# Gated sigmoid attention over pixels, then a truncated Fourier convolution

A Trainium2 kernel in Tile, and a series of changes to it. Each change is traced through the code, then its result is given.

The kernel keeps each pair of samples as a `[P, N]` tile of 128 channel rows and normalizes it with `bn_stats` and small averaging matmuls. For each 512-query block, `energies` fills six PSUM banks per burst with float32r matmuls of split high and low parts, ScalarE applies the sigmoid, and `attend` accumulates the values into `acc` on TensorE. The first pair's Fourier layer is cut into steps that `place` spreads through the second pair's attention loop, and the second pair's Fourier layer runs afterwards with eight PSUM banks. DRAM tile `ad` rearranges data between the forward width and height transforms, and `vd` between the mixing and the inverse height transform. Semaphores derived from tile accesses order engines and DMAs, tags with a fixed number of slots bound the buffers, and `issue_after` fixes the issue order of some VectorE steps.

## The reference

~~~python
import numpy as np
import jax
import jax.numpy as jnp
def _softmax(x, axis=-1):
    return jax.nn.softmax(x, axis=axis)
def _gelu(x):
    return jax.nn.gelu(x, approximate=True)
def _silu(x):
    return jax.nn.silu(x)
def _sigmoid(x):
    return jax.nn.sigmoid(x)
def _layernorm(x, axis=-1, eps=1e-5):
    m = jnp.mean(x, axis=axis, keepdims=True)
    v = jnp.var(x, axis=axis, keepdims=True)
    return (x - m) / jnp.sqrt(v + eps)
def _scatter_add(tgt, idx, src, axis=0):
    return tgt.at[idx].add(src)
def _segment_sum(src, seg, n):
    return jax.ops.segment_sum(src, seg, n)
kernel_name = 'mk_conv_preact_d2_conv_nchw64_e1c7c7'
def setup_inputs(seed: int = 0):
    np.random.seed(seed)
    _w = jnp.asarray
    def _rec_inputs():
        import jax
        import jax.numpy as jnp
        _gk = jax.random.key(seed)
        x = -0.0006537 + 1.001 * jax.random.normal(jax.random.fold_in(_gk, 1), (4, 64, 96, 96), jnp.float32)
        return x
    x = _rec_inputs()
    def _L0_conv_setup():
        import jax, jax.numpy as jnp
        import numpy as np
        key = jax.random.key(seed)
        ks = jax.random.split(key, 10)
        B, C, H, W = (4, 64, 96, 96)
        C8 = C // 8
        R = C // 16
        s = 0.05
        return {'x': jax.random.normal(ks[0], (B, C, H, W), dtype=jnp.float32), 'wq': jax.random.normal(ks[1], (C8, C), dtype=jnp.float32) * s, 'bq': jnp.zeros((C8,), dtype=jnp.float32), 'wk': jax.random.normal(ks[2], (C8, C), dtype=jnp.float32) * s, 'bk': jnp.zeros((C8,), dtype=jnp.float32), 'wv': jax.random.normal(ks[3], (C, C), dtype=jnp.float32) * s, 'bv': jnp.zeros((C,), dtype=jnp.float32), 'ca_w1': jax.random.normal(ks[4], (R, C), dtype=jnp.float32) * s, 'ca_w2': jax.random.normal(ks[5], (C, R), dtype=jnp.float32) * s}
    _L0_conv_all = _L0_conv_setup()
    _L0_conv_in = {k: v for k, v in _L0_conv_all.items() if k in ('wq', 'bq', 'wk', 'bk', 'wv', 'bv', 'ca_w1', 'ca_w2', )}
    del _L0_conv_all
    def _L1_conv_setup():
        import jax, jax.numpy as jnp
        import numpy as np
        key = jax.random.key(seed)
        ks = jax.random.split(key, 5)
        B, C_in, C_out, H, W, k = (16, 64, 64, 256, 256, 16)
        scale = 1.0 / (C_in * C_out)
        return {'u': jax.random.normal(ks[0], (B, C_in, H, W), dtype=jnp.float32), 'W_pos_re': scale * jax.random.normal(ks[1], (C_in, C_out, k, k), dtype=jnp.float32), 'W_pos_im': scale * jax.random.normal(ks[2], (C_in, C_out, k, k), dtype=jnp.float32), 'W_neg_re': scale * jax.random.normal(ks[3], (C_in, C_out, k, k), dtype=jnp.float32), 'W_neg_im': scale * jax.random.normal(ks[4], (C_in, C_out, k, k), dtype=jnp.float32)}
    _L1_conv_all = _L1_conv_setup()
    _L1_conv_in = {k: v for k, v in _L1_conv_all.items() if k in ('W_pos_re', 'W_pos_im', 'W_neg_re', 'W_neg_im', )}
    del _L1_conv_all
    return {
        "x": x,
        "L0_conv_wq": _L0_conv_in["wq"],
        "L0_conv_bq": _L0_conv_in["bq"],
        "L0_conv_wk": _L0_conv_in["wk"],
        "L0_conv_bk": _L0_conv_in["bk"],
        "L0_conv_wv": _L0_conv_in["wv"],
        "L0_conv_bv": _L0_conv_in["bv"],
        "L0_conv_ca_w1": _L0_conv_in["ca_w1"],
        "L0_conv_ca_w2": _L0_conv_in["ca_w2"],
        "L1_conv_W_pos_re": _L1_conv_in["W_pos_re"],
        "L1_conv_W_pos_im": _L1_conv_in["W_pos_im"],
        "L1_conv_W_neg_re": _L1_conv_in["W_neg_re"],
        "L1_conv_W_neg_im": _L1_conv_in["W_neg_im"],
    }
def reference(x, L0_conv_wq, L0_conv_bq, L0_conv_wk, L0_conv_bk, L0_conv_wv, L0_conv_bv, L0_conv_ca_w1, L0_conv_ca_w2, L1_conv_W_pos_re, L1_conv_W_pos_im, L1_conv_W_neg_re, L1_conv_W_neg_im):
    import jax
    import jax.numpy as jnp
    def _L0_conv_ref(x, wq, bq, wk, bk, wv, bv, ca_w1, ca_w2):
        import jax, jax.numpy as jnp
        import numpy as np
        B, C, H, W = x.shape
        N = H * W
        q = jnp.einsum('bchw,oc->bohw', x, wq) + bq[None, :, None, None]
        k = jnp.einsum('bchw,oc->bohw', x, wk) + bk[None, :, None, None]
        v = jnp.einsum('bchw,oc->bohw', x, wv) + bv[None, :, None, None]
        Q = q.reshape(B, -1, N)
        K = k.reshape(B, -1, N)
        V = v.reshape(B, C, N)
        energy = jnp.einsum('bcn,bcm->bnm', Q, K)
        att = jax.nn.sigmoid(energy)
        out = jnp.einsum('bcm,bnm->bcn', V, att).reshape(B, C, H, W)
        out = out + x
        avg = out.mean(axis=(2, 3))
        mx = out.max(axis=(2, 3))
        def mlp(f):
            h = jax.nn.relu(jnp.einsum('bc,rc->br', f, ca_w1))
            return jnp.einsum('br,cr->bc', h, ca_w2)
        scale = jax.nn.sigmoid(mlp(avg) + mlp(mx))
        return out * scale[:, :, None, None]
    def _L1_conv_ref(u, W_pos_re, W_pos_im, W_neg_re, W_neg_im):
        import jax, jax.numpy as jnp
        import numpy as np
        B, C_in, H, W = u.shape
        C_out = W_pos_re.shape[1]
        k = W_pos_re.shape[2]
        W_half = W // 2 + 1
        k_h = min(k, H // 2)
        k_w = min(k, W_half)
        R_pos = (W_pos_re + 1j * W_pos_im)[:, :, :k_h, :k_w]
        R_neg = (W_neg_re + 1j * W_neg_im)[:, :, :k_h, :k_w]
        u_hat = jnp.fft.rfft2(u, norm='ortho')
        top = jnp.einsum('bchw,cohw->bohw', u_hat[:, :, :k_h, :k_w], R_pos)
        bot = jnp.einsum('bchw,cohw->bohw', u_hat[:, :, H - k_h:, :k_w], R_neg)
        v_hat = jnp.zeros((B, C_out, H, W_half), dtype=u_hat.dtype)
        v_hat = v_hat.at[:, :, :k_h, :k_w].set(top)
        v_hat = v_hat.at[:, :, H - k_h:, :k_w].set(bot)
        return jnp.fft.irfft2(v_hat, s=(H, W), norm='ortho')
    def _gn(v, G=32, eps=1e-5):
        B_, C_, H_, W_ = v.shape
        g = v.reshape(B_, G, C_ // G, H_, W_)
        m = jnp.mean(g, axis=(2, 3, 4), keepdims=True)
        s = jnp.var(g, axis=(2, 3, 4), keepdims=True)
        return ((g - m) / jnp.sqrt(s + eps)).reshape(v.shape)
    def _ln_c(v, eps=1e-6):
        m = jnp.mean(v, axis=1, keepdims=True)
        s = jnp.var(v, axis=1, keepdims=True)
        return (v - m) / jnp.sqrt(s + eps)
    def _ln_t(v, eps=1e-5):
        m = jnp.mean(v, axis=-1, keepdims=True)
        s = jnp.var(v, axis=-1, keepdims=True)
        return (v - m) / jnp.sqrt(s + eps)
    def _to_tokens(v):
        B_, C_, H_, W_ = v.shape
        return v.reshape(B_, C_, H_ * W_).transpose(0, 2, 1)
    def _from_tokens(t, like):
        B_, C_, H_, W_ = like.shape
        return t.transpose(0, 2, 1).reshape(B_, C_, H_, W_)
    x = x + _L0_conv_ref(_gn(x), L0_conv_wq, L0_conv_bq, L0_conv_wk, L0_conv_bk, L0_conv_wv, L0_conv_bv, L0_conv_ca_w1, L0_conv_ca_w2)
    x = x + _L1_conv_ref(_gn(x), L1_conv_W_pos_re, L1_conv_W_pos_im, L1_conv_W_neg_re, L1_conv_W_neg_im)
    return x
~~~

## The kernel

This version passes the check below.

~~~python
from contextlib import ExitStack
import concourse.bass as bass
import concourse.tile as tile
from concourse import mybir
from concourse._compat import with_exitstack
F32 = mybir.dt.float32
F32R = mybir.dt.float32r
AF = mybir.ActivationFunctionType
ALU = mybir.AluOpType
AX = mybir.AxisListType
PSUM = bass.MemoryType.PSUM
P = 128
B, C, H, W = 4, 64, 96, 96
N = H * W
NPAIR = B // 2
C8 = C // 8
R = C // 16
KW = 16
KH = 32
NB = 512
NBLK = N // NB
NCH = N // P
BURST = 6
PART = 3
BURSTS = 2 * NCH // BURST
U = KH * KW * 6
UPAD = 26
STRIP = 8 * W
NSTRIP = N // STRIP
GN_EPS = 1e-5
FIRST = {"wq": P, "wk": P, "wv": P, "pav": P, "bq": 1, "bk": 1, "low": 2, "nhalf": 1, "bv": P}
SECOND = {"w1": 2 * R, "w2": P, "ident": P, "fw": 2 * KW, "fh": 4 * KH, "gh": H, "gw": 4 * W}
PLACE, _at = {}, 0
for _name, _n in {**FIRST, **SECOND}.items():
    PLACE[_name] = slice(_at, _at + _n)
    _at += _n
NCONST = _at
NFIRST = sum(FIRST.values())
@with_exitstack
def tile_kernel(ctx: ExitStack, tc: tile.TileContext, x, cst, spec, out):
    nc = tc.nc
    xf = x.rearrange("b c h w -> (b c) (h w)")
    outf = out.rearrange("b c h w -> (b c) (h w)")
    const = ctx.enter_context(tc.tile_pool(name="const", bufs=1))
    xpool = ctx.enter_context(tc.tile_pool(name="xpool", bufs=1))
    small = ctx.enter_context(tc.tile_pool(name="small", bufs=2))
    work = ctx.enter_context(tc.tile_pool(name="work", bufs=1))
    dram = ctx.enter_context(tc.tile_pool(name="dram", bufs=1, space=bass.MemoryType.DRAM))
    cs = const.tile([P, NCONST], F32, tag="cs", name="cs")
    nc.scalar.dma_start(cs[:, :NFIRST], cst[:, :NFIRST])
    xs = []
    for p in range(NPAIR):
        xt = xpool.tile([P, N], F32, tag=f"x{p}", name=f"x{p}")
        for s in range(9):
            cols = bass.ts(s, N // 9)
            queue = nc.scalar if p == 0 and s % 3 == 1 else nc.sync
            queue.dma_start(xt[:, cols], xf[bass.ts(p, P), cols])
        xs.append(xt)
    nc.scalar.dma_start(cs[:, NFIRST:], cst[:, NFIRST:])
    def named(name, rows=P):
        return cs[:rows, PLACE[name]]
    pav, nhalf, low_sb, ident = named("pav"), named("nhalf"), named("low"), named("ident")
    turn = [0]
    def evacuate(dst, src):
        turn[0] ^= 1
        if turn[0]:
            nc.vector.tensor_copy(dst, src)
        else:
            nc.scalar.copy(dst, src)
    def group_stats(stats, bank, name):
        mv = small.tile([P, 2], F32, tag="mv", name=f"mv_{name}")
        mr = small.tile([P, 2], F32, tag=f"mr_{name}", name=f"mr_{name}")
        t = small.tile([P, 1], F32, tag="t", name=f"t_{name}")
        def first():
            nc.vector.bn_aggr(mv, stats.rearrange("p s k -> p (s k)"))
        def second():
            pm = bank(f"pm_{name}")
            nc.tensor.matmul(pm[:, 0:1], pav, mv[:, 0:1], start=True, stop=True)
            nc.vector.tensor_copy(mr[:, 0:1], pm[:, 0:1])
            d = small.tile([P, 1], F32, tag="d", name=f"d_{name}")
            nc.vector.tensor_tensor(d, mv[:, 0:1], mr[:, 0:1], ALU.subtract)
            nc.vector.scalar_tensor_tensor(t, d, d, mv[:, 1:2], ALU.mult, ALU.add)
        def third():
            pv = bank(f"pv_{name}")
            nc.tensor.matmul(pv[:, 0:1], pav, t, start=True, stop=True)
            ve = small.tile([P, 1], F32, tag="ve", name=f"ve_{name}")
            nc.vector.tensor_scalar(ve, pv[:, 0:1], GN_EPS, None, ALU.add)
            nc.gpsimd.tensor_tensor(mr[:, 1:2], ve, nhalf, ALU.pow)
        return mr, [first, second, third]
    def normalize(dst, src, mr):
        nc.vector.tensor_scalar(dst, src, mr[:, 0:1], mr[:, 1:2], ALU.subtract, ALU.mult)
    class Layer1:
        def __init__(self, p, gate, bank, move, queues):
            self.p, self.gate, self.bank, self.move = p, gate, bank, move
            self.queues = queues
            self.stats = small.tile([P, 2 * NSTRIP, 6], F32, tag="stats1", name=f"stats1_{p}")
            self.xts = {}
            self.ad = dram.tile([H, 2 * KW, P], F32, tag=f"ad{p}", name=f"ad_{p}")
            self.ah = None
            self.vt = None
            self.vd = dram.tile([6, KH, KW * C], F32, tag=f"vd{p}", name=f"vd_{p}")
            self.outs = {}
        def result(self, s, old, load=True):
            p, cols = self.p, bass.ts(s, STRIP)
            if load:
                nc.sync.dma_start(old, xf[bass.ts(p, P), cols])
            nc.vector.scalar_tensor_tensor(xs[p][:, cols], xs[p][:, cols], self.gate, old,
                                           ALU.mult, ALU.add)
            for i in (2 * s, 2 * s + 1):
                nc.vector.bn_stats(self.stats[:, i, :], xs[p][:, bass.ts(i, STRIP // 2)])
        def stats_steps(self):
            p = self.p
            mr, steps = group_stats(self.stats, self.bank, f"l1_{p}")
            self.rs = small.tile([P, 3, 2], F32, tag="rs", name=f"rs_{p}")
            def spread():
                pr = self.bank(f"pr_{p}")
                for b in range(2):
                    for part in range(2):
                        nc.tensor.matmul(pr[bass.ts(part, C), bass.ts(b, 2)],
                                         ident[:, bass.ts(b, C)], mr, start=True, stop=True)
                v = pr[:, :4].rearrange("q (b t) -> q t b", t=2)
                m = small.tile([P, 2], F32, tag="m", name=f"m_{p}")
                nc.vector.tensor_scalar(m, v[:, 0, :], float(-H), None, ALU.mult)
                nc.vector.tensor_copy(self.rs[:, 0, :], v[:, 1, :])
                nc.vector.tensor_scalar(self.rs[:, 1, :], v[:, 1, :], -1.0, None, ALU.mult)
                nc.vector.tensor_tensor(self.rs[:, 2, :], m, self.rs[:, 0, :], ALU.mult)
            return steps + [spread]
        def transposes(self, r):
            pt = self.bank(f"pt_{self.p}_{r}")
            for i in range(4):
                nc.tensor.transpose(pt[:W, bass.ts(i, P)], xs[self.p][:, bass.ts(4 * r + i, W)],
                                    ident)
            self.xts[r] = work.tile([W, NB], F32, tag="xT", bufs=5, name=f"xT_{self.p}_{r}")
            self.move(self.xts[r], pt[:W, :])
        def along_w(self, m):
            pa = self.bank(f"pa_{self.p}_{m}")
            for g in range(4):
                nc.tensor.matmul(pa[bass.ts(g, 2 * KW), :], named("fw", W), self.xts[4 * m + g],
                                 start=True, stop=True)
            ae = work.tile([P, NB], F32, tag="ae", bufs=2, name=f"ae_{self.p}_{m}")
            self.move(ae, pa)
            if self.ah is None:
                self.ah = work.tile([P, 2 * KW * P], F32, tag="ah", name=f"ah_{self.p}")
            for g in range(4):
                self.queues[0].dma_start(
                    self.ad[16 * m + 4 * g:16 * m + 4 * g + 4].rearrange("i k c -> k i c"),
                    ae[bass.ts(g, 2 * KW), :].rearrange("k (i c) -> k i c", c=P))
            rows = bass.ts(m, 16)
            self.queues[0].dma_start(self.ah[rows, :], self.ad[rows].rearrange("h k c -> h (k c)"))
        def along_h(self, i):
            b, half = i // 2, i % 2
            ah = self.ah.rearrange("h (s k b c) -> h s k b c", k=KW, b=2, c=C)
            u = self.ut[:, :U].rearrange("q (h k s b) -> q h k s b", k=KW, s=3, b=2)
            if i == 0:
                nc.vector.memset(self.ut[:, U:], 0.0)
            pu = self.bank(f"pu_{self.p}_{i}")
            fh = named("fh", H)
            for k in range(KW // 2):
                for s in range(2):
                    for part in range(2):
                        first = KH * (2 - s - part)
                        nc.tensor.matmul(pu[bass.ts(part, C), bass.ts(k, 2 * KH)],
                                         ah[:H, s, half * (KW // 2) + k, b, :],
                                         fh[:, first:first + 2 * KH],
                                         start=(s == 0), stop=(s == 1))
            v = pu.rearrange("q (k s h) -> q k s h", s=2, h=KH)
            ks = bass.ts(half, KW // 2)
            nc.vector.tensor_scalar(u[:, :, ks, 1:3, b].rearrange("q h k s -> q k s h"), v,
                                    self.rs[:, 0, b:b + 1], None, ALU.mult)
            nc.vector.tensor_scalar(u[:, :, ks, 0, b].rearrange("q h k -> q k h"),
                                    v[:, :, 1, :], self.rs[:, 1, b:b + 1], None, ALU.mult)
        def constant_mode(self):
            for rows, slot, op in ((slice(0, C), 1, ALU.add), (slice(C, P), 2, ALU.add),
                                   (slice(C, P), 0, ALU.subtract)):
                at = self.ut[rows, 2 * slot:2 * slot + 2]
                nc.vector.tensor_tensor(at, at, self.rs[rows, 2, :], op)
        def weights(self, q):
            for g in range(4):
                nc.sync.dma_start(self.wts[4 * q + g], spec[4 * q + g])
        def mix(self, q, half):
            if self.vt is None:
                self.vt = work.tile([P, 2, KW, C], F32, tag="ah", name=f"vt_{self.p}")
            pv = self.bank(f"pv_{self.p}_{q}_{half}")
            for k in range(KW // 2):
                kw = half * (KW // 2) + k
                for g in range(4):
                    at = ((4 * q + g) * KW + kw) * 6
                    nc.tensor.matmul(pv[bass.ts(g, 32), bass.ts(k, C)], self.ut[:, at:at + 32],
                                     self.wts[4 * q + g][:, bass.ts(kw, C)],
                                     start=True, stop=True)
            vm = self.vms[q]
            self.move(vm[:, bass.ts(half, NB)], pv)
            if half == 0:
                return
            for g in range(4):
                self.queues[g % 2].dma_start(self.vd[:, 4 * q + g, :], vm[32 * g:32 * g + 6, :])
            if q % 4 == 3:
                rows = slice(4 * q - 12, 4 * q + 4)
                vd = self.vd.rearrange("(s b) h m -> b h s m", b=2)
                for b in range(2):
                    for part in range(2):
                        to = 64 * b + 32 * part
                        self.queues[part].dma_start(
                            self.vt[to + rows.start:to + rows.stop, :, :, :].rearrange(
                                "h e k o -> h e (k o)"),
                            vd[b, rows, 1 - part:3 - part, :])
        def back_h(self, which):
            HQ = H // 4
            pz = [self.bank(f"pz_{self.p}_{b}_{m}") for b, m in which]
            for i in range(16):
                for j in range(4):
                    for n, (b, m) in enumerate(which):
                        rows = bass.ts(b, 2 * KH)
                        nc.tensor.matmul(
                            pz[n][bass.ts(j, 2 * KW), bass.ts(i, HQ)],
                            self.vt[rows, :, :, 16 * m + i].rearrange("q e k -> q (e k)"),
                            cs[rows, PLACE["gh"]][:, bass.ts(j, HQ)], start=True, stop=True)
            for n, (b, m) in enumerate(which):
                at = C * b + 16 * m
                self.move(self.z[:, :, at:at + 16].rearrange("q h m -> q m h"),
                          pz[n][:, :16 * HQ].rearrange("q (m h) -> q m h", h=HQ))
        def back_w(self, i, x1d):
            s = i // 2
            cols = bass.ts(s, STRIP)
            if i % 2 == 0:
                self.old = work.tile([P, STRIP], F32, tag="old", bufs=2, name=f"x1_{self.p}_{s}")
                nc.sync.dma_start(self.old, x1d[:, cols])
            py = self.bank(f"py_{self.p}_{i}")
            nc.tensor.matmul(py[:, :4 * W], self.z[:, i, :], named("gw"), start=True, stop=True)
            o = self.old[:, bass.ts(i % 2, 4 * W)]
            nc.vector.tensor_tensor(o, py[:, :4 * W], o, ALU.add)
            if i % 2:
                nc.sync.dma_start(outf[bass.ts(self.p, P), cols], self.old)
    with tc.tile_pool(name="kv", bufs=1) as kvp, \
            tc.tile_pool(name="q", bufs=2) as qp, \
            tc.tile_pool(name="att", bufs=2) as attp, \
            tc.tile_pool(name="ps_s", bufs=1, space=PSUM) as ps_s, \
            tc.tile_pool(name="ps_a", bufs=2, space=PSUM) as ps_a:
        eb = [ps_s.tile([P, PART, NB], F32, tag=f"e{i}", name=f"e{i}") for i in range(2)]
        kT = kvp.tile([P, NCH // 2, P], F32R, tag="kT", name="kT")
        vT = kvp.tile([P, NCH, P], F32, tag="vT", name="vT")
        def bank_a(name):
            return ps_a.tile([P, NB], F32, tag="a", name=name)
        def halves(src, bias, name):
            u = qp.tile([P, NB], F32, tag="full", name=f"full_{name}", bufs=1)
            h = qp.tile([P, NB], F32R, tag="high", name=f"high_{name}")
            nc.vector.tensor_scalar(u, src, bias, None, ALU.add)
            nc.vector.tensor_copy(h, u)
            return u, h
        mark = [None]
        def low_or_high(dst, u, h, is_low):
            mark[0] = nc.vector.scalar_tensor_tensor(dst, h.bitcast(F32), is_low, u,
                                                     ALU.mult, ALU.add)
        def later(step):
            with tc.issue_after(mark[0].ins):
                step()
        def keys(p, s):
            pp = bank_a(f"pk_{p}_{s}")
            nc.tensor.matmul(pp, named("wk"), xs[p][:, bass.ts(s, NB)], start=True, stop=True)
            ku, kh = halves(pp, named("bk"), f"k_{p}_{s}")
            for e in range(2):
                rows = slice(64 * e, 64 * e + 64)
                of_e = [t[rows, :].rearrange("p (a e m) -> p a e m", e=2, m=P)[:, :, e, :]
                        for t in (ku, kh)]
                low_or_high(kT[rows, 2 * s:2 * s + 2, :], *of_e, low_sb[rows, 1:2])
        def values_of(p, s):
            pp = bank_a(f"pv_{p}_{s}")
            for i in range(4):
                nc.tensor.matmul(pp[:, bass.ts(i, P)], xs[p][:, bass.ts(4 * s + i, P)],
                                 named("wv"), start=True, stop=True)
            nc.vector.tensor_tensor(
                vT[:, 4 * s:4 * s + 4, :], pp.rearrange("p (i m) -> p i m", m=P),
                named("bv").unsqueeze(1).to_broadcast([P, 4, P]), ALU.add)
        def queries(p, n):
            pq = bank_a(f"pq_{p}_{n}")
            nc.tensor.matmul(pq, named("wq"), xs[p][:, bass.ts(n, NB)], start=True, stop=True)
            qu, qh = halves(pq, named("bq"), f"q_{p}_{n}")
            q = qp.tile([P, NB], F32R, tag="q", name=f"q_{p}_{n}")
            low_or_high(q, qu, qh, low_sb[:, 0:1])
            return q
        def energies(p, n, g, q):
            for i in range(BURST):
                t = BURST * g + i
                r = 32 * (t % 4)
                nc.tensor.matmul(eb[i // PART][:, i % PART, :], kT[r:r + 32, t // 4, :],
                                 q[r:r + 32, :], start=True, stop=True)
            at = attp.tile([P, BURST, NB], F32, tag="att", name=f"at_{p}_{n}_{g}")
            for h in range(BURST // PART):
                nc.scalar.activation(at[:, bass.ts(h, PART), :], eb[h], AF.Sigmoid)
            return at
        def attend(acc, g, at):
            for i in range(BURST):
                j, b = (BURST * g + i) // 2, i % 2
                half = slice(b * C, (b + 1) * C)
                nc.tensor.matmul(acc[half, :], vT[:, j, half], at[:, i, :],
                                 start=(j == 0), stop=(j == NCH - 1))
        def stats_of(p):
            stats = small.tile([P, NBLK, 6], F32, tag="stats", name=f"stats0_{p}")
            mr, steps = group_stats(stats, bank_a, f"l0_{p}")
            each = [lambda s=s: nc.vector.bn_stats(stats[:, s, :], xs[p][:, bass.ts(s, NB)])
                    for s in range(NBLK)]
            norm = [lambda s=s: normalize(xs[p][:, bass.ts(s, NB)], xs[p][:, bass.ts(s, NB)], mr)
                    for s in range(NBLK)]
            return each + steps, norm
        sums = [small.tile([P, NBLK], F32, tag=f"sums{p}", name=f"sums_{p}") for p in range(2)]
        maxs = [small.tile([P, NBLK], F32, tag=f"maxs{p}", name=f"maxs_{p}") for p in range(2)]
        def after(p):
            f = small.tile([P, 2], F32, tag="f", name=f"f_{p}")
            hid = small.tile([2 * R, 2], F32, tag="hid", name=f"hid_{p}")
            gate = small.tile([P, 1], F32, tag="gate", name=f"gate_{p}")
            def means():
                tot = small.tile([P, 1], F32, tag="tot", name=f"tot_{p}")
                nc.vector.tensor_reduce(tot, sums[p], AX.X, ALU.add)
                nc.vector.tensor_scalar(f[:, 0:1], tot, 1.0 / N, None, ALU.mult)
                nc.vector.tensor_reduce(f[:, 1:2], maxs[p], AX.X, ALU.max)
            def hidden():
                ph = bank_a(f"ph_{p}")
                nc.tensor.matmul(ph[:2 * R, 0:2], named("w1"), f, start=True, stop=True)
                nc.vector.tensor_scalar(hid, ph[:2 * R, 0:2], 0.0, None, ALU.max)
            def gates():
                pg = bank_a(f"pg_{p}")
                nc.tensor.matmul(pg[:, 0:2], named("w2", 2 * R), hid, start=True, stop=True)
                gsum = small.tile([P, 1], F32, tag="gsum", name=f"gsum_{p}")
                nc.vector.tensor_reduce(gsum, pg[:, 0:2], AX.X, ALU.add)
                nc.scalar.activation(gate, gsum, AF.Sigmoid)
            return gate, [means, hidden, gates]
        each, norm0 = stats_of(0)
        for step in each:
            step()
        norm0[0]()
        norm0[1]()
        keys(0, 0)
        q = queries(0, 0)
        values_of(0, 0)
        later(norm0[2])
        keys(0, 1)
        values_of(0, 1)
        T = NPAIR * NBLK * BURSTS
        mid = [[] for _ in range(T)]
        end = [[] for _ in range(T)]
        for s in range(2, NBLK):
            end[s - 2] += [lambda s=s: keys(0, s)]
            mid[s - 1] += [lambda s=s: values_of(0, s)]
            if s + 1 < NBLK:
                end[s - 2] += [lambda s=s: later(norm0[s + 1])]
        each, norm1 = stats_of(1)
        for i, step in enumerate(each + norm1):
            end[(2 + i // 3) * BURSTS + 2] += [lambda step=step: later(step)]
        last = (NBLK - 1) * BURSTS
        for s in range(NBLK):
            t = last + -(-(4 * s + 1) // 3)
            end[t] += [lambda s=s: keys(1, s)]
            mid[t + 1] += [lambda s=s: values_of(1, s)]
        first = NBLK * BURSTS
        def place(offset, every, steps):
            for i, step in enumerate(steps):
                end[first + offset + every * i] += [lambda step=step: later(step)]
        gate, steps = after(0)
        place(2, 2, steps)
        old_of = lambda s: work.tile([P, STRIP], F32, tag="old", bufs=2, name=f"old_0_{s}")
        l1 = Layer1(0, gate, bank_a, lambda dst, src: nc.vector.tensor_copy(dst, src),
                    (nc.sync, nc.sync))
        x1d = dram.tile([P, N], F32, tag="x1", name="x1d")
        place(9, 3, [lambda s=s: (l1.result(s, old_of(s)), nc.sync.dma_start(
            x1d[:, bass.ts(s, STRIP)], xs[0][:, bass.ts(s, STRIP)])) for s in range(NSTRIP)])
        place(13, 2, [lambda r=r: l1.transposes(r) for r in range(H // 4)])
        place(22, 8, [lambda m=m: l1.along_w(m) for m in range(H // 16)])
        place(64, 2, l1.stats_steps())
        def workspace():
            ws = xpool.tile([P, N], F32, tag="x0", name="ws")
            l1.ut = ws[:, :U + UPAD]
            at = 3104
            l1.wts = [ws[:, at + 1024 * i:at + 1024 * (i + 1)] for i in range(4)] * (KH // 4)
            l1.vms = [ws[:, at + 4096:at + 5120]] * (KH // 4)
            l1.z = ws[:, at:at + 3072].rearrange("q (h m) -> q h m", m=P)
        place(76, 1, [workspace])
        place(80, 4, [lambda i=i: l1.along_h(i) for i in range(4)])
        place(98, 1, [l1.constant_mode])
        place(100, 10, [lambda q=q: l1.weights(q) for q in range(KH // 4)])
        for half in range(2):
            place(106 + 3 * half, 10, [lambda q=q, half=half: l1.mix(q, half)
                                       for q in range(KH // 4)])
        place(200, 4, [lambda i=i: l1.back_h([(i % 2, i // 2)]) for i in range(8)])
        place(244, 3, [lambda i=i: l1.back_w(i, x1d) for i in range(H // 4)])
        at = energies(0, 0, 0, q)
        qn = None
        for t in range(T):
            p, n, g = t // (NBLK * BURSTS), t // BURSTS % NBLK, t % BURSTS
            nxt = None
            if t + 1 < T:
                p1, n1, g1 = (t + 1) // (NBLK * BURSTS), (t + 1) // BURSTS % NBLK, (t + 1) % BURSTS
                if g1 == 0:
                    q = qn
                nxt = energies(p1, n1, g1, q)
            for step in mid[t]:
                step()
            if g == 0:
                acc = bank_a(f"acc_{p}_{n}")
            attend(acc, g, at)
            at = nxt
            if g == BURSTS - 4 and t + 4 < T:
                m = t // BURSTS + 1
                qn = queries(m // NBLK, m % NBLK)
            for step in end[t]:
                step()
            if g == BURSTS - 1:
                blk = xs[p][:, bass.ts(n, NB)]
                nc.vector.scalar_tensor_tensor(blk, acc, 1.0, blk, ALU.mult, ALU.add,
                                               accum_out=sums[p][:, n:n + 1])
                mark[0] = nc.vector.tensor_reduce(maxs[p][:, n:n + 1], blk, AX.X, ALU.max)
        gate, steps = after(1)
        for step in steps:
            step()
    with tc.tile_pool(name="tail", bufs=1) as tail, \
            tc.tile_pool(name="ps1", bufs=8, space=PSUM) as ps:
        def bank(name):
            return ps.tile([P, NB], F32, tag="b", name=name)
        l1 = Layer1(1, gate, bank, evacuate, (nc.scalar, nc.gpsimd))
        x_again = xpool.tile([P, N], F32, tag="x0", name="x_again")
        for s in range(9):
            cols = bass.ts(s, N // 9)
            nc.sync.dma_start(x_again[:, cols], xf[bass.ts(1, P), cols])
        l1.ut = tail.tile([P, U + UPAD], F32, tag="u", name="u_1")
        l1.wts = [tail.tile([P, KW * C], F32, tag="wt", bufs=12, name=f"wt_{i}")
                  for i in range(12)]
        l1.vms = [tail.tile([P, KW * C], F32, tag="vm", bufs=3, name=f"vm_{q}")
                  for q in range(KH // 4)]
        l1.z = tail.tile([P, H // 4, P], F32, tag="z", name="z_1")
        for s in range(NSTRIP):
            l1.result(s, x_again[:, bass.ts(s, STRIP)], load=False)
            l1.transposes(2 * s)
            l1.transposes(2 * s + 1)
            if s % 2:
                l1.along_w(s // 2)
        for step in l1.stats_steps():
            step()
        for q in range(3):
            l1.weights(q)
        w_late = xpool.tile([P, N], F32, tag="x0", name="w_late")
        l1.wts += [w_late[:, bass.ts(i, KW * C)] for i in range(8)]
        l1.weights(3)
        l1.weights(4)
        for i in range(4):
            l1.along_h(i)
        l1.constant_mode()
        for q in range(KH // 4):
            if q < 3:
                l1.wts += [tail.tile([P, KW * C], F32, tag="wt", bufs=12, name=f"wt_{q}_{g}")
                           for g in range(4)]
                l1.weights(q + 5)
            l1.mix(q, 0)
            l1.mix(q, 1)
        for i in range(4):
            l1.back_h([(0, i), (1, i)])
        HG = 4
        for g in range(H // 4 // HG):
            py = [bank(f"py_{g}_{j}") for j in range(4)]
            for i in range(HG):
                for j in range(4):
                    rows = bass.ts(j, 2 * KW)
                    nc.tensor.matmul(py[j][:, bass.ts(i, W)], l1.z[rows, HG * g + i, :],
                                     named("gw")[rows, bass.ts(j, W)], start=True, stop=True)
            cols = bass.ts(g, 4 * HG * W)
            part = xs[1][:, cols].rearrange("q (i j w) -> q j i w", j=4, w=W)
            for j in range(4):
                nc.vector.tensor_tensor(
                    part[:, j, :, :], py[j][:, :HG * W].rearrange("q (i w) -> q i w", w=W),
                    part[:, j, :, :], ALU.add)
            (nc.sync, nc.scalar)[g % 2].dma_start(outf[bass.ts(1, P), cols], xs[1][:, cols])
def _constants(l0):
    import numpy as np
    kh = np.r_[0:KH // 2, H - KH // 2:H]
    kw = np.arange(KW)
    tw = 2 * np.pi * ((np.arange(W)[:, None] * kw) % W) / W
    th = 2 * np.pi * ((np.arange(H)[:, None] * kh) % H) / H
    cw, sw, ch, sh = np.cos(tw), np.sin(tw), np.cos(th), np.sin(th)
    ortho = 1.0 / np.sqrt(H * W)
    twice = np.where(kw == 0, 1.0, 2.0)[:, None] * ortho
    row = np.arange(P)
    a = np.zeros((P, NCONST), np.float32)
    def put(name, what, rows=slice(0, P)):
        a[rows, PLACE[name]] = what
    for name, w, bias in (("wq", "wq", "bq"), ("wk", "wk", "bk")):
        for col in range(P):
            b, o = col // 32 % 2, col % C8
            a[b * C:(b + 1) * C, PLACE[name].start + col] = l0[w][o]
            a[col, PLACE[bias].start] = l0[bias][o]
    for b in range(2):
        rows = slice(b * C, (b + 1) * C)
        a[rows, PLACE["wv"].start + b * C:PLACE["wv"].start + (b + 1) * C] = l0["wv"].T
        a[rows, PLACE["w1"].start + b * R:PLACE["w1"].start + (b + 1) * R] = l0["ca_w1"].T
        a[b * R:(b + 1) * R, PLACE["w2"].start + b * C:PLACE["w2"].start + (b + 1) * C] = \
            l0["ca_w2"].T
    put("bv", np.tile(l0["bv"], 2)[None, :])
    put("pav", np.kron(np.eye(P // 2), np.full((2, 2), 0.5)))
    put("low", -np.stack([row // 8 % 2, row // 16 % 2], 1))
    put("nhalf", -0.5)
    put("ident", np.eye(P))
    put("fw", np.concatenate([cw, -sw], 1) * ortho, slice(0, W))
    put("fh", np.concatenate([-ch, sh, ch, -sh], 1), slice(0, H))
    gh = np.concatenate([ch.T, sh.T], 0).reshape(2 * KH, H // 4, 4).transpose(0, 2, 1)
    put("gh", np.tile(gh.reshape(2 * KH, H), (2, 1)))
    put("gw", np.kron(np.eye(4), np.concatenate([twice * cw.T, -twice * sw.T], 0)))
    return a
def kernel(**inputs):
    import numpy as np
    import concourse.bacc as bacc
    from concourse.bass_utils import run_bass_kernel_spmd
    given = {k: np.asarray(a) for k, a in inputs.items()}
    l0 = {k[len("L0_conv_"):]: a for k, a in given.items() if k.startswith("L0_conv_")}
    rows = [np.stack([given[f"L1_conv_W_{s}_re"], given[f"L1_conv_W_{s}_im"]])
            .transpose(3, 0, 1, 4, 2) for s in ("pos", "neg")]
    sent = {
        "x": given["x"],
        "cst": _constants(l0),
        "spec": np.concatenate(rows).reshape(KH, P, KW * C),
    }
    nc = bacc.Bacc("TRN2", target_bir_lowering=False, num_devices=1)
    arrays, args = {}, []
    for name, a in sent.items():
        arrays[f"in_{name}_dram"] = np.ascontiguousarray(a)
        args.append(nc.dram_tensor(f"in_{name}_dram", a.shape, mybir.dt.from_np(a.dtype),
                                   kind="ExternalInput").ap())
    args.append(nc.dram_tensor("out_0_dram", (B, C, H, W), F32, kind="ExternalOutput").ap())
    with tile.TileContext(nc) as tc:
        tile_kernel(tc, *args)
    r = run_bass_kernel_spmd(nc, [arrays], core_ids=[0])
    return r.results[0]["out_0_dram"]
~~~

## The check

Each version is built for the chip and then run in the instruction-level simulator with its race detector on. The run must end, and the outputs must be finite and agree with the reference within bounds. A version can fail by a data race (a PSUM bank conflict among them), a semaphore race, a deadlock, NaN or inf, wrong values, a read of memory that it has not written, or a refusal by the build. The simulator fills memory that was never written with NaN and refuses most reads of bytes that still belong to an earlier tile. Tile gives a tile its slot at its first write; tiles of one tag take their slots in the order in which the code first writes them, while other ready work may be reordered; a deadlock over slots is found when the kernel is built.

## Change 1, to the kernel above

~~~diff
--- before.py
+++ after.py
@@ -242,8 +242,9 @@
         def bank_a(name):
             return ps_a.tile([P, NB], F32, tag="a", name=name)
         def halves(src, bias, name):
-            u = qp.tile([P, NB], F32, tag="full", name=f"full_{name}", bufs=1)
-            h = qp.tile([P, NB], F32R, tag="high", name=f"high_{name}")
+            shape = [P, src.shape[-1]]
+            u = qp.tile(shape, F32, tag="full", name=f"full_{name}", bufs=1)
+            h = qp.tile(shape, F32R, tag="high", name=f"high_{name}")
             nc.vector.tensor_scalar(u, src, bias, None, ALU.add)
             nc.vector.tensor_copy(h, u)
             return u, h
@@ -256,13 +257,14 @@
                 step()
         def keys(p, s):
             pp = bank_a(f"pk_{p}_{s}")
-            nc.tensor.matmul(pp, named("wk"), xs[p][:, bass.ts(s, NB)], start=True, stop=True)
-            ku, kh = halves(pp, named("bk"), f"k_{p}_{s}")
+            src = xs[p][:, bass.ts(s, NB)].rearrange("p (a e m) -> p e a m", e=2, m=P)
             for e in range(2):
-                rows = slice(64 * e, 64 * e + 64)
-                of_e = [t[rows, :].rearrange("p (a e m) -> p a e m", e=2, m=P)[:, :, e, :]
-                        for t in (ku, kh)]
-                low_or_high(kT[rows, 2 * s:2 * s + 2, :], *of_e, low_sb[rows, 1:2])
+                cols = bass.ts(e, P // 2)
+                nc.tensor.matmul(pp[cols, :NB // 2], named("wk")[:, cols], src[:, e, :, :],
+                                 start=True, stop=True)
+            ku, kh = halves(pp[:, :NB // 2], named("bk"), f"k_{p}_{s}")
+            low_or_high(kT[:, 2 * s:2 * s + 2, :].rearrange("p a m -> p (a m)"), ku, kh,
+                        low_sb[:, 1:2])
         def values_of(p, s):
             pp = bank_a(f"pv_{p}_{s}")
             for i in range(4):
~~~

`keys` now projects even and odd chunks with two half-width matmuls into separate partition halves of `pp`, and `halves` sizes its tiles from its source. Two things are to be checked: whether the two `start=True` matmuls into one bank of `pp` leave each other's result intact, and whether every chunk reaches the `kT` rows and column that `energies` reads.

`pp` is one bank of 512 fp32 columns. The matmul for e = 0 writes partitions 0-63 and the one for e = 1 writes 64-127, both in columns 0-255. By the Trainium skill ("PSUM — Partial Sum Buffer"), a starting matmul clears status bits, not data, and only on the 32-partition quadrants it writes. The two cover disjoint quadrants and neither accumulates, so both results stand. `halves` reads only `pp[:, :NB // 2]`, so columns 256-511 are never read.

`src[:, e, :, :]` holds chunks `4 * s` + 2a + e for a = 0, 1, so partition half e gets that chunk in columns 128a to 128a + 127. The flattened `kT[:, 2 * s:2 * s + 2, :]` places it at column 2s + a. `energies` reads chunk j of sample b at t = 2j + b: rows 64(j % 2) + 32b, column j // 2. For j = 4s + 2a + e these are half e and column 2s + a. Bias and `low_sb` go by row over all 128 rows, so every chunk arrives where it is read.

Verdict: it passes the check.

Result: the version passed the check.

## Change 2, to the kernel above

~~~diff
--- before.py
+++ after.py
@@ -130,7 +130,7 @@
             for i in range(4):
                 nc.tensor.transpose(pt[:W, bass.ts(i, P)], xs[self.p][:, bass.ts(4 * r + i, W)],
                                     ident)
-            self.xts[r] = work.tile([W, NB], F32, tag="xT", bufs=5, name=f"xT_{self.p}_{r}")
+            self.xts[r] = work.tile([W, NB], F32, tag="xT", bufs=4, name=f"xT_{self.p}_{r}")
             self.move(self.xts[r], pt[:W, :])
         def along_w(self, m):
             pa = self.bank(f"pa_{self.p}_{m}")
@@ -237,13 +237,13 @@
             tc.tile_pool(name="ps_s", bufs=1, space=PSUM) as ps_s, \
             tc.tile_pool(name="ps_a", bufs=2, space=PSUM) as ps_a:
         eb = [ps_s.tile([P, PART, NB], F32, tag=f"e{i}", name=f"e{i}") for i in range(2)]
-        kT = kvp.tile([P, NCH // 2, P], F32R, tag="kT", name="kT")
+        kT = kvp.tile([P, BURSTS, 2, P], F32R, tag="kT", name="kT")
         vT = kvp.tile([P, NCH, P], F32, tag="vT", name="vT")
         def bank_a(name):
             return ps_a.tile([P, NB], F32, tag="a", name=name)
         def halves(src, bias, name):
             u = qp.tile([P, NB], F32, tag="full", name=f"full_{name}", bufs=1)
-            h = qp.tile([P, NB], F32R, tag="high", name=f"high_{name}")
+            h = qp.tile([P, NB], F32R, tag="high", name=f"high_{name}", bufs=1)
             nc.vector.tensor_scalar(u, src, bias, None, ALU.add)
             nc.vector.tensor_copy(h, u)
             return u, h
@@ -258,11 +258,11 @@
             pp = bank_a(f"pk_{p}_{s}")
             nc.tensor.matmul(pp, named("wk"), xs[p][:, bass.ts(s, NB)], start=True, stop=True)
             ku, kh = halves(pp, named("bk"), f"k_{p}_{s}")
-            for e in range(2):
-                rows = slice(64 * e, 64 * e + 64)
-                of_e = [t[rows, :].rearrange("p (a e m) -> p a e m", e=2, m=P)[:, :, e, :]
-                        for t in (ku, kh)]
-                low_or_high(kT[rows, 2 * s:2 * s + 2, :], *of_e, low_sb[rows, 1:2])
+            for i in range(4):
+                g, k = divmod(4 * s + i, 3)
+                rows = (slice(0, 64), slice(64, P), slice(0, P))[k]
+                low_or_high(kT[rows, g, k // 2, :], ku[rows, bass.ts(i, P)],
+                            kh[rows, bass.ts(i, P)], low_sb[rows, 1:2])
         def values_of(p, s):
             pp = bank_a(f"pv_{p}_{s}")
             for i in range(4):
@@ -279,11 +279,22 @@
             low_or_high(q, qu, qh, low_sb[:, 0:1])
             return q
         def energies(p, n, g, q):
-            for i in range(BURST):
-                t = BURST * g + i
-                r = 32 * (t % 4)
-                nc.tensor.matmul(eb[i // PART][:, i % PART, :], kT[r:r + 32, t // 4, :],
-                                 q[r:r + 32, :], start=True, stop=True)
+            half = NB // 2
+            right, left = slice(half, NB), slice(0, half)
+            for k, group, cols in ((2, 1, right), (0, 0, slice(0, NB)), (1, 1, slice(0, NB)),
+                                   (2, 0, left)):
+                for b in range(2):
+                    i = 2 * k + b
+                    rows = bass.ts(2 * group + b, 32)
+                    mm = nc.tensor.matmul(
+                        eb[i // PART][:, i % PART, cols], kT[rows, g, k // 2, :], q[rows, cols],
+                        start=True, stop=True)
+                    if cols == right:
+                        first = mm
+                    elif cols == left and b == 0:
+                        tc.add_manual_dep(mm.ins, first.ins.name, mybir.DependencyInfo(
+                            mybir.DependencyClass.Sync, mybir.DependencyReason.DATA),
+                            reason="one bank, two row groups")
             at = attp.tile([P, BURST, NB], F32, tag="att", name=f"at_{p}_{n}_{g}")
             for h in range(BURST // PART):
                 nc.scalar.activation(at[:, bass.ts(h, PART), :], eb[h], AF.Sigmoid)
~~~

The change regroups `kT` by burst, splits each burst's third chunk across two row groups with an added dependency, and takes one buffer each from `xT` and `high`. Two things are to be checked: whether matmuls from different row groups into one `eb` bank never overlap, and whether every `xT` slot can be freed for the next `transposes` while the `ps_a` banks are held.

For k = 2 and b = 0, i is 4, the bank `eb[1][:, 1, :]`. The first pass writes its columns 256-511 from rows 64-95 of `kT` and `q`; the fourth writes columns 0-255 from rows 0-31. Both cover all 128 partitions. The Trainium skill ("PSUM — Partial Sum Buffer") says different row tiles may not write one bank and quadrant together, and that software must synchronize them.

The added edge runs from the left matmul to `first`, which after both b is the right-half matmul of i = 5. Both ends are on PE. Two TensorE instructions get queue order only from Tile. The edge fixes issue order and adds no semaphore wait. The 512 columns of i = 0 in between are spacing, not a wait, so the two writes of that `eb` bank are unordered.

With four `xT` slots, `transposes(4m + 4)` can hold one `ps_a` bank while `acc` holds the other. `acc` needs no `xT` to finish its block, so its bank goes to `along_w(m)`, which frees the slots. That place holds.

Verdict: it fails with a data race.

Result: the version failed with a data race.

~~~text
PsumBankConflict: PSUM bank conflict (core 0): PE WRITE(e1_108) and the earlier PE WRITE(e1_108) both use PSUM bank 4, partitions 0-31, and nothing orders them: the earlier instruction is PE instruction #14 and engine PE is only synchronized with PE instructions through #8. PSUM collision: two Tensor Engine matmuls from different row tiles (stationary operands at SBUF partitions 64 and 0, tiling mode 32x128) write the same PSUM bank quadrant (partitions 0-127 and 0-127) without ordering. The PE array runs different row tiles of one tiling mode concurrently; on trn2 this is NRT error 1004 (PSUM_COLLISION) at 4 or more fp32 columns per matmul and silently wrong sums at 1-2 columns. Order the two with a semaphore wait, or put them on different banks. (neuron-cc's scheduler fences such pairs, in a pass concourse does not run; Tile serializes the accesses to each PSUM bank.)
[cut]
~~~

## Change 3, on top of change 1

~~~diff
--- before.py
+++ after.py
@@ -90,11 +90,11 @@
     def normalize(dst, src, mr):
         nc.vector.tensor_scalar(dst, src, mr[:, 0:1], mr[:, 1:2], ALU.subtract, ALU.mult)
     class Layer1:
-        def __init__(self, p, gate, bank, move, queues):
+        def __init__(self, p, gate, bank, move, queues, weight_queue):
             self.p, self.gate, self.bank, self.move = p, gate, bank, move
-            self.queues = queues
+            self.queues, self.weight_queue = queues, weight_queue
             self.stats = small.tile([P, 2 * NSTRIP, 6], F32, tag="stats1", name=f"stats1_{p}")
-            self.xts = {}
+            self.xts, self.moved, self.move_rows = {}, [], None
             self.ad = dram.tile([H, 2 * KW, P], F32, tag=f"ad{p}", name=f"ad_{p}")
             self.ah = None
             self.vt = None
@@ -106,8 +106,11 @@
                 nc.sync.dma_start(old, xf[bass.ts(p, P), cols])
             nc.vector.scalar_tensor_tensor(xs[p][:, cols], xs[p][:, cols], self.gate, old,
                                            ALU.mult, ALU.add)
+            if load:
+                self.measure(s)
+        def measure(self, s):
             for i in (2 * s, 2 * s + 1):
-                nc.vector.bn_stats(self.stats[:, i, :], xs[p][:, bass.ts(i, STRIP // 2)])
+                nc.vector.bn_stats(self.stats[:, i, :], xs[self.p][:, bass.ts(i, STRIP // 2)])
         def stats_steps(self):
             p = self.p
             mr, steps = group_stats(self.stats, self.bank, f"l1_{p}")
@@ -131,14 +134,20 @@
                 nc.tensor.transpose(pt[:W, bass.ts(i, P)], xs[self.p][:, bass.ts(4 * r + i, W)],
                                     ident)
             self.xts[r] = work.tile([W, NB], F32, tag="xT", bufs=5, name=f"xT_{self.p}_{r}")
-            self.move(self.xts[r], pt[:W, :])
+            if self.move_rows is None:
+                self.move(self.xts[r], pt[:W, :])
+            elif r < 8:
+                self.move_rows(self.xts[r], pt[:W, :])
+            else:
+                with tc.issue_after(self.moved[r // 4 - 2].ins):
+                    self.move_rows(self.xts[r], pt[:W, :])
         def along_w(self, m):
             pa = self.bank(f"pa_{self.p}_{m}")
             for g in range(4):
                 nc.tensor.matmul(pa[bass.ts(g, 2 * KW), :], named("fw", W), self.xts[4 * m + g],
                                  start=True, stop=True)
             ae = work.tile([P, NB], F32, tag="ae", bufs=2, name=f"ae_{self.p}_{m}")
-            self.move(ae, pa)
+            self.moved.append((self.move_rows or self.move)(ae, pa))
             if self.ah is None:
                 self.ah = work.tile([P, 2 * KW * P], F32, tag="ah", name=f"ah_{self.p}")
             for g in range(4):
@@ -176,7 +185,7 @@
                 nc.vector.tensor_tensor(at, at, self.rs[rows, 2, :], op)
         def weights(self, q):
             for g in range(4):
-                nc.sync.dma_start(self.wts[4 * q + g], spec[4 * q + g])
+                self.weight_queue.dma_start(self.wts[4 * q + g], spec[4 * q + g])
         def mix(self, q, half):
             if self.vt is None:
                 self.vt = work.tile([P, 2, KW, C], F32, tag="ah", name=f"vt_{self.p}")
@@ -219,6 +228,25 @@
                 at = C * b + 16 * m
                 self.move(self.z[:, :, at:at + 16].rearrange("q h m -> q m h"),
                           pz[n][:, :16 * HQ].rearrange("q (m h) -> q m h", h=HQ))
+        def back_h_wide(self, i):
+            b, e, half = i // 4, i // 2 % 2, i % 2
+            rows, ks = bass.ts(b, 2 * KH), bass.ts(half, KW // 2)
+            pz = self.bank(f"pz_{self.p}_{i}")
+            nc.tensor.matmul(pz[:H, :], cs[rows, PLACE["gh"]],
+                             self.vt[rows, e, ks, :].rearrange("q k o -> q (k o)"),
+                             start=True, stop=True)
+            zt = work.tile([P, NB], F32, tag="ae", bufs=2, name=f"zt_{self.p}_{i}")
+            self.move(zt[:H, :], pz[:H, :])
+            if i == 0:
+                self.zd = dram.tile([H, 2, 2 * KW, C], F32, tag="zd", name=f"zd_{self.p}")
+            first = e * KW + half * (KW // 2)
+            nc.sync.dma_start(self.zd[:, b, first:first + KW // 2, :],
+                              zt[:H, :].rearrange("h (k o) -> h k o", o=C))
+            if i % 4 == 3:
+                for j in range(4):
+                    nc.sync.dma_start(
+                        self.z[bass.ts(j, 2 * KW), :, bass.ts(b, C)],
+                        self.zd[bass.ts(j, H // 4), b, :, :].rearrange("h k o -> k h o"))
         def back_w(self, i, x1d):
             s = i // 2
             cols = bass.ts(s, STRIP)
@@ -361,7 +389,7 @@
         place(2, 2, steps)
         old_of = lambda s: work.tile([P, STRIP], F32, tag="old", bufs=2, name=f"old_0_{s}")
         l1 = Layer1(0, gate, bank_a, lambda dst, src: nc.vector.tensor_copy(dst, src),
-                    (nc.sync, nc.sync))
+                    (nc.sync, nc.sync), nc.sync)
         x1d = dram.tile([P, N], F32, tag="x1", name="x1d")
         place(9, 3, [lambda s=s: (l1.result(s, old_of(s)), nc.sync.dma_start(
             x1d[:, bass.ts(s, STRIP)], xs[0][:, bass.ts(s, STRIP)])) for s in range(NSTRIP)])
@@ -382,7 +410,7 @@
         for half in range(2):
             place(106 + 3 * half, 10, [lambda q=q, half=half: l1.mix(q, half)
                                        for q in range(KH // 4)])
-        place(200, 4, [lambda i=i: l1.back_h([(i % 2, i // 2)]) for i in range(8)])
+        place(200, 3, [lambda i=i: l1.back_h_wide(i) for i in range(8)])
         place(244, 3, [lambda i=i: l1.back_w(i, x1d) for i in range(H // 4)])
         at = energies(0, 0, 0, q)
         qn = None
@@ -417,7 +445,8 @@
             tc.tile_pool(name="ps1", bufs=8, space=PSUM) as ps:
         def bank(name):
             return ps.tile([P, NB], F32, tag="b", name=name)
-        l1 = Layer1(1, gate, bank, evacuate, (nc.scalar, nc.gpsimd))
+        l1 = Layer1(1, gate, bank, evacuate, (nc.sync, nc.scalar), nc.gpsimd)
+        l1.move_rows = lambda dst, src: nc.scalar.copy(dst, src)
         x_again = xpool.tile([P, N], F32, tag="x0", name="x_again")
         for s in range(9):
             cols = bass.ts(s, N // 9)
@@ -434,6 +463,8 @@
             l1.transposes(2 * s + 1)
             if s % 2:
                 l1.along_w(s // 2)
+        for s in range(NSTRIP):
+            l1.measure(s)
         for step in l1.stats_steps():
             step()
         for q in range(3):
~~~

The first pair's inverse height transform becomes wide matmuls rearranged through DRAM tile `zd`, while the second pair gets new queues, deferred `bn_stats` and ScalarE copies ordered by `issue_after`. Two things are to be checked: whether `back_h_wide` fills `z` in the row, height and channel order `back_w` reads, and whether each `moved` entry exists and can issue before the copies queued behind it.

Column 24j + h of `gh` stands for height 4h + j. Each `back_h_wide` call yields 96 such rows by 8 modes of 64 channels, exactly one 512-column bank, and stores them in `zd` at mode row 16e + 8·`half`. Four calls complete one sample's 32 mode rows. The four loads then put `zd` rows 24j to 24j + 23 into `z[32j + 16e + k, h, 64b + o]`. `gw` maps row block j to columns 96j onward, and `back_w(i)` reads h = i, so its four column blocks are heights 4i to 4i + 3. `zd` and `z` are tracked, so loads wait for the stores and `back_w` for the loads.

The second pair runs four `transposes`, then `along_w`, which appends one entry. In group m = `r // 4`, entries 0 to m - 1 exist, and m - 2 is requested from r = 8 on. That `ae` copy needs group m - 2's `xT` tiles, its earlier `pa` bank and the `ae` slot freed by m - 4's stores. None needs a copy from group m, so no circle forms. `measure` fills all 24 `stats` entries before `bn_aggr`.

Verdict: it passes the check.

Result: the version passed the check.

## Change 4, to the kernel above

~~~diff
--- before.py
+++ after.py
@@ -237,7 +237,7 @@
             tc.tile_pool(name="ps_s", bufs=1, space=PSUM) as ps_s, \
             tc.tile_pool(name="ps_a", bufs=2, space=PSUM) as ps_a:
         eb = [ps_s.tile([P, PART, NB], F32, tag=f"e{i}", name=f"e{i}") for i in range(2)]
-        kT = kvp.tile([P, NCH // 2, P], F32R, tag="kT", name="kT")
+        kT = kvp.tile([P, BURSTS, 2, P], F32R, tag="kT", name="kT")
         vT = kvp.tile([P, NCH, P], F32, tag="vT", name="vT")
         def bank_a(name):
             return ps_a.tile([P, NB], F32, tag="a", name=name)
@@ -258,11 +258,11 @@
             pp = bank_a(f"pk_{p}_{s}")
             nc.tensor.matmul(pp, named("wk"), xs[p][:, bass.ts(s, NB)], start=True, stop=True)
             ku, kh = halves(pp, named("bk"), f"k_{p}_{s}")
-            for e in range(2):
-                rows = slice(64 * e, 64 * e + 64)
-                of_e = [t[rows, :].rearrange("p (a e m) -> p a e m", e=2, m=P)[:, :, e, :]
-                        for t in (ku, kh)]
-                low_or_high(kT[rows, 2 * s:2 * s + 2, :], *of_e, low_sb[rows, 1:2])
+            for i in range(4):
+                g, k = divmod(4 * s + i, 3)
+                rows = (slice(0, 64), slice(64, P), slice(0, P))[k]
+                low_or_high(kT[rows, g, k // 2, :], ku[rows, bass.ts(i, P)],
+                            kh[rows, bass.ts(i, P)], low_sb[rows, 1:2])
         def values_of(p, s):
             pp = bank_a(f"pv_{p}_{s}")
             for i in range(4):
@@ -279,11 +279,15 @@
             low_or_high(q, qu, qh, low_sb[:, 0:1])
             return q
         def energies(p, n, g, q):
-            for i in range(BURST):
-                t = BURST * g + i
-                r = 32 * (t % 4)
-                nc.tensor.matmul(eb[i // PART][:, i % PART, :], kT[r:r + 32, t // 4, :],
-                                 q[r:r + 32, :], start=True, stop=True)
+            half = NB // 2
+            right, left = slice(half, NB), slice(0, half)
+            for k, group, cols in ((2, 1, right), (0, 0, slice(0, NB)), (1, 1, slice(0, NB)),
+                                   (2, 0, left)):
+                for b in range(2):
+                    i = 2 * k + b
+                    rows = bass.ts(2 * group + b, 32)
+                    nc.tensor.matmul(eb[i // PART][:, i % PART, cols], kT[rows, g, k // 2, :],
+                                     q[rows, cols], start=True, stop=True)
             at = attp.tile([P, BURST, NB], F32, tag="att", name=f"at_{p}_{n}_{g}")
             for h in range(BURST // PART):
                 nc.scalar.activation(at[:, bass.ts(h, PART), :], eb[h], AF.Sigmoid)
~~~

The change stores `kT` by burst in a `[P, BURSTS, 2, P]` tile and has `energies` compute each burst's third chunk in two column halves from different row groups. Two things are to be checked: whether the larger `kT` fits in SBUF beside the other pools' tiles, and whether the two row groups' matmuls into one bank of `eb` are kept from overlapping.

`kT` grows from 36·128 to 24·2·128 four-byte elements, from 18432 to 24576 bytes per partition. Beside it, `vT` takes 36864, `cs` 1549·4 = 6196, the two tiles of `xpool` 73728, and the `q` pool five buffers of 2048, or 10240. `work` takes 10240 for `xT`, 4096 for `ae`, 16384 for `ah` and 6144 for `old`, or 36864.

These come to 188468 bytes, and `small` adds over 2000 more with the doubled `stats1` and `stats` tiles. The `att` pool opens after `kv` and `q` and needs 2·6·512·4 = 24576. The sum passes 215000, while the Trainium skill ("SBUF — State Buffer") leaves about 208 KiB, 212992 bytes, usable. `att` has no room, so the build stops at that pool.

The second place is a fault too. For i = 4, the bank `eb[1][:, 1, :]` gets its right half from rows 64-95 and its left half from rows 0-31, with only PE issue order between them and no semaphore wait. Pool allocation fails first, so no matmul runs.

Verdict: the build refuses it.

Result: the version was refused by the build.

~~~text
ValueError: Not enough space for pool "att" with 24 kb per partition, max_allocated=0 in MemoryType.SB. There was 20.09375 kb per partition left
  Pool allocated at kernel.py:236
  line 530, in kernel: tile_kernel(tc, *args)
~~~
